# A change to a kernel

A Trainium2 kernel in raw Bass. Each change is traced through the code before it is run; then its result is given, and at the end why.

## The inputs

From the reference program:

~~~python
kernel_name = 'mk_cond_resid_d2_seqx_r4_b7c9f4'
_drawn_inputs = setup_inputs
def setup_inputs(seed: int=0):
    np.random.seed(seed)
    _w = jnp.asarray
    def _rec_inputs():
        import jax
        import jax.numpy as jnp
        _rk = jax.random.key(seed)
        x = -0.000125 + 0.9999 * jax.random.normal(jax.random.fold_in(_rk, 1), (32, 256, 256), jnp.float32)
        _lenS = 256 - jax.random.randint(jax.random.fold_in(_rk, 7), (32,), 0, max(1, 256 // 4) + 1, jnp.int32)
        _lenS2 = 256 - jax.random.randint(jax.random.fold_in(_rk, 8), (32,), 0, max(1, 256 // 4) + 1, jnp.int32)
        cond_1024 = 0.00782532 + 1.00527 * jax.random.normal(jax.random.fold_in(_rk, 11), (32, 256), jnp.float32)
        return (x, cond_1024)
    x, cond_1024 = _rec_inputs()
    def _L0_cond_setup():
        import jax, jax.numpy as jnp
        import numpy as np
        INV_SQRT2 = 0.7071067811865476
        key = jax.random.key(seed)
        k1, k2, k3, k4 = jax.random.split(key, 4)
        B, N, d = (8, 1024, 256)
        scale = 1.0 / np.sqrt(d)
        return {'v': jax.random.normal(k1, (B, N, d), dtype=jnp.float32), 'q_pool': jax.random.normal(k2, (B, d), dtype=jnp.float32), 'W1': jax.random.normal(k3, (d, d), dtype=jnp.float32) * scale, 'b1': jnp.zeros((d,), dtype=jnp.float32), 'W2': jax.random.normal(k4, (d, d), dtype=jnp.float32) * scale, 'b2': jnp.zeros((d,), dtype=jnp.float32)}
    _L0_cond_all = _L0_cond_setup()
    _L0_cond_in = {k: v for k, v in _L0_cond_all.items() if k in ('W1', 'b1', 'W2', 'b2')}
    del _L0_cond_all
    def _L1_cond_setup():
        import jax, jax.numpy as jnp
        import numpy as np
        N, T, D, H = (64, 128, 256, 256)
        key = jax.random.key(seed)
        k1, k2, k3, k4 = jax.random.split(key, 4)
        x = jax.random.normal(k1, (N, T, D), dtype=jnp.float32)
        h0 = jax.random.normal(k2, (N, H), dtype=jnp.float32)
        Wx = jax.random.normal(k3, (D, H), dtype=jnp.float32) / np.sqrt(D)
        Wh = jax.random.normal(k4, (H, H), dtype=jnp.float32) / np.sqrt(H)
        b = jnp.zeros((H,), dtype=jnp.float32)
        return {'x': x, 'h0': h0, 'Wx': Wx, 'Wh': Wh, 'b': b}
    _L1_cond_all = _L1_cond_setup()
    _L1_cond_in = {k: v for k, v in _L1_cond_all.items() if k in ('Wx', 'Wh', 'b')}
    del _L1_cond_all
    return {'x': x, 'cond_1024': cond_1024, 'L0_cond_W1': _L0_cond_in['W1'], 'L0_cond_b1': _L0_cond_in['b1'], 'L0_cond_W2': _L0_cond_in['W2'], 'L0_cond_b2': _L0_cond_in['b2'], 'L1_cond_Wx': _L1_cond_in['Wx'], 'L1_cond_Wh': _L1_cond_in['Wh'], 'L1_cond_b': _L1_cond_in['b']}
def setup_inputs(seed=0):
    import zlib
    import numpy as np
    out = dict(_drawn_inputs(seed))
    spreads = {'L0_cond_b1': (0.0, 0.8), 'L0_cond_b2': (0.0, 0.8), 'L1_cond_b': (0.0, 0.475)}
    factors = {}
    for name, (base, spread) in spreads.items():
        noise = np.random.default_rng([zlib.crc32(name.encode()), seed]).standard_normal(out[name].shape)
        drawn = base * np.exp(spread * noise) if base else spread * noise
        out[name] = jnp.asarray(drawn.astype(out[name].dtype))
    for name, factor in factors.items():
        out[name] = (out[name] * factor).astype(out[name].dtype)
    return out
~~~

## The kernel

This version passes the check below.

~~~python
from contextlib import ExitStack
import concourse.bass as bass
from concourse import mybir
F32 = mybir.dt.float32
BF16 = mybir.dt.bfloat16
F16 = mybir.dt.float16
ALU = mybir.AluOpType
ACT = mybir.ActivationFunctionType
AX = mybir.AxisListType.X
P = 128
DMA = 16
I32 = mybir.dt.int32
EXPONENT = 0x7F000000
def build(nc, x, w1_cond, w2, wx, wh, b_rows, out):
    CHUNKS, HALVES, N = x.shape[1:]
    D = HALVES * P
    B = w1_cond.shape[2] - D - 2
    CS = N // B
    T = CHUNKS * CS
    assert (B, D, T, CS) == (32, 256, 256, 16)
    BLOCKS = [(0, 0), (0, 1), (1, 1), (1, 0)]
    SPLIT = 3 * P
    with ExitStack() as ctx:
        def sb(name, shape, dt=F32):
            return ctx.enter_context(nc.sbuf_tensor(name, shape, dt))
        def sem(name):
            return ctx.enter_context(nc.semaphore(name))
        w1_t = sb("w1_t", [P, HALVES, D + B + 2])
        w2_t = sb("w2_t", [P, HALVES, D])
        wx_sb = sb("wx_sb", [P, HALVES, D])
        wh_floor = sb("wh_floor", [P, 1 + HALVES * D])
        wh_sb = wh_floor[:, 1:]
        half_b = sb("half_b", [P, HALVES, 2])
        ones = sb("ones", [P, P], BF16)
        small = sb("small", [P, P], BF16)
        largest = sb("largest", [P, 1])
        scale_t = sb("scale_t", [P, 1])
        unscale = sb("unscale", [P, 1])
        wh_a = sb("wh_a", [P, SPLIT], F16)
        wh_b = sb("wh_b", [P, SPLIT], F16)
        wh_last = sb("wh_last", [P, P])
        h0 = sb("h0", [P, HALVES, B])
        scales = sb("scales", [P, 256], BF16)
        gate_consts = sb("gate_consts", [P, 2])
        gate_terms = sb("gate_terms", [P, 2])
        b_parts = sb("b_parts", [P, D])
        z = sb("z", [P, HALVES, B])
        tanh_z = sb("tanh_z", [P, HALVES, B])
        silu2 = sb("silu2", [P, HALVES, B])
        g_t = sb("g_t", [P, HALVES, B])
        x1 = sb("x1", [P, CHUNKS, HALVES, N])
        h_t = sb("h_t", [P, CHUNKS, HALVES, N])
        h1 = sb("h1", [P, 2, HALVES, B], F16)
        h2 = sb("h2", [P, 2, HALVES, B], F16)
        banks = [[ctx.enter_context(nc.psum_tensor(f"banks_{s}{e}", [P, HALVES, 512], F32)) for e in range(2)]
                 for s in range(2)]
        bank = [[[b[:, m, :] for m in range(HALVES)] for b in slot] for slot in banks]
        pre = [[[b[:, 0:N // 2].rearrange("p (s b) -> p s b", b=B) for b in parity] for parity in slot]
               for slot in bank]
        scale_ps = bank[1][1][1][:, 256:257]
        COPIES = 4
        z_ps = [[bank[1][0][m][:, 256 + layer * P:256 + (layer + 1) * P].rearrange("p (n b) -> p n b", b=B)
                 for m in range(HALVES)] for layer in range(2)]
        b_loaded = sem("b_loaded")
        w1_loaded = [sem(f"w1_loaded_{k}") for k in range(HALVES)]
        w2_loaded = sem("w2_loaded")
        wx_loaded = sem("wx_loaded")
        wh_loaded = sem("wh_loaded")
        x_first_loaded = sem("x_first_loaded")
        x_loaded = [sem(f"x_loaded_{c}") for c in range(CHUNKS)]
        ones_ready = sem("ones_ready")
        half_b_ready = sem("half_b_ready")
        b_cleared = sem("b_cleared")
        b_ready = sem("b_ready")
        floor_ready = sem("floor_ready")
        small_ready = sem("small_ready")
        consts_ready = sem("consts_ready")
        largest_ready = sem("largest_ready")
        scale_product = sem("scale_product")
        unscale_ready = sem("unscale_ready")
        scale_ready = sem("scale_ready")
        h0_ready = sem("h0_ready")
        scales_ready = sem("scales_ready")
        terms_ready = sem("terms_ready")
        wh_a_ready = sem("wh_a_ready")
        wh_b_ready = sem("wh_b_ready")
        wh_last_ready = sem("wh_last_ready")
        z1_product = sem("z1_product")
        z2_product = sem("z2_product")
        z_ready = sem("z_ready")
        tanh_z1_ready = sem("tanh_z1_ready")
        tanh_z2_ready = sem("tanh_z2_ready")
        silu_ready = sem("silu_ready")
        g_ready = sem("g_ready")
        x1_ready = sem("x1_ready")
        pre_ready = [sem(f"pre_ready_{m}") for m in range(HALVES)]
        h1_ready = [sem(f"h1_ready_{m}") for m in range(HALVES)]
        h_ready = sem("h_ready")
        h2_ready = [sem(f"h2_ready_{m}") for m in range(HALVES)]
        out_ready = sem("out_ready")
        out_stored = sem("out_stored")
        STORES = [(c, 0, CS, (c + 1) * CS // 2) for c in range(CHUNKS - 1)]
        STORES += [(CHUNKS - 1, 0, 8, T // 2 - 4), (CHUNKS - 1, 8, 4, T // 2 - 2), (CHUNKS - 1, 12, 2, T // 2 - 1),
                   (CHUNKS - 1, 14, 2, T // 2)]
        FIRST = N // 2
        BIAS_AT = {7: (0, 0), 8: (0, 1), 11: (1, 0), 12: (1, 1)}
        def high_half(tile):
            return tile.bitcast(BF16).rearrange("p (n two) -> p n two", two=2)[:, :, 1]
        block = ctx.enter_context(nc.Block())
        @block.sync
        def _(sp):
            sp.dma_start(w1_t[:, 0, :], w1_cond[:, 0, :]).then_inc(w1_loaded[0], DMA)
            sp.dma_start(wh_sb, wh).then_inc(wh_loaded, DMA)
            sp.dma_start(w2_t[:], w2).then_inc(w2_loaded, DMA)
            sp.dma_start(x1[:, 0, :, 0:FIRST], x[:, 0, :, 0:FIRST]).then_inc(x_first_loaded, DMA)
            sp.dma_start(wx_sb[:], wx).then_inc(wx_loaded, DMA)
            sp.dma_start(x1[:, 0, :, FIRST:N], x[:, 0, :, FIRST:N]).then_inc(x_loaded[0], DMA)
            sp.wait_ge(w2_loaded, DMA)
            sp.wait_ge(wx_loaded, DMA)
            for c in range(1, CHUNKS):
                sp.dma_start(x1[:, c, :, :], x[:, c, :, :]).then_inc(x_loaded[c], DMA)
            for c, first, steps, count in STORES:
                sp.wait_ge(out_ready, count)
                cols = slice(first * B, (first + steps) * B)
                sp.dma_start(out[:, c, :, cols], h_t[:, c, :, cols]).then_inc(out_stored, DMA)
            sp.wait_ge(out_stored, DMA * len(STORES))
        @block.gpsimd
        def _(pool):
            nc.gpsimd.memset(b_parts[:], 0.0).then_inc(b_cleared, 1)
        @block.scalar
        def _(act):
            act.dma_start(w1_t[:, 1, :], w1_cond[:, 1, :]).then_inc(w1_loaded[1], DMA)
            act.wait_ge(b_cleared, 1)
            act.dma_start(b_parts[32:97:32, :], b_rows).then_inc(b_loaded, DMA)
            act.wait_ge(half_b_ready, 1)
            for m in range(HALVES):
                act.wait_ge(z1_product, m + 1)
                nc.scalar.activation(tanh_z[:, m, :], z_ps[0][m][:, 0, :], ACT.Tanh, bias=half_b[:, m, 0:1],
                                     scale=0.5).then_inc(tanh_z1_ready, 1)
                nc.scalar.activation(z[:, m, :], z_ps[0][m][:, 0, :], ACT.Identity, bias=w1_t[:, m, D + B:D + B + 1])\
                    .then_inc(z_ready, 1)
            act.wait_ge(unscale_ready, 1)
            unscale_reg = act.alloc_register("unscale_reg")
            act.reg_load(unscale_reg, unscale[0:1, 0:1].bitcast(I32))
            for m in range(HALVES):
                act.wait_ge(z2_product, m + 1)
                nc.scalar.activation(tanh_z[:, m, :], z_ps[1][m][:, 0, :], ACT.Tanh, bias=half_b[:, m, 1:2],
                                     scale=0.25).then_inc(tanh_z2_ready, 1)
            for t in range(T):
                c, s = t // CS, t % CS
                z_t = banks[c % 2][s % 2][:, :, s // 2 * B:(s // 2 + 1) * B]
                act.wait_ge(pre_ready[0], t + 1)
                if t < T - 1:
                    nc.scalar.activation(h1[:, t % 2, 0, :], z_t[:, 0, :], ACT.Tanh, scale=unscale_reg).then_inc(h1_ready[0], 1)
                act.wait_ge(pre_ready[1], t + 1)
                nc.scalar.activation(h_t[:, c, :, s * B:(s + 1) * B], z_t, ACT.Tanh,
                                     scale=unscale_reg).then_inc(h_ready, 1)
                if t < T - 1:
                    nc.scalar.activation(h1[:, t % 2, 1, :], z_t[:, 1, :], ACT.Tanh, scale=unscale_reg).then_inc(h1_ready[1], 1)
        @block.tensor
        def _(pe):
            def warm_up(n, into):
                for _ in range(n):
                    nc.tensor.matmul(into[:, 256:256 + P], ones[:], ones[:], start=True, stop=True)
            def gate_layer(layer, w_t, operand, product, loaded):
                for m in range(HALVES):
                    for k in range(HALVES):
                        if m == 0 and loaded:
                            pe.wait_ge(loaded[k], DMA)
                        done = nc.tensor.matmul(z_ps[layer][m], w_t[:, k, m * P:(m + 1) * P],
                                                operand[:, k, :].unsqueeze(1).to_broadcast([P, COPIES, B]),
                                                start=(k == 0), stop=(k == HALVES - 1))
                    done.then_inc(product, 1)
            def lay_bias(c, e, m, opens=True):
                nc.tensor.matmul(pre[c % 2][e][m], high_half(b_parts[:, m * P:(m + 1) * P]), scales[:],
                                 start=opens, stop=False, skip_group_check=True)
            def lay_input(i):
                c, part = i // 16, i // 8 % 2
                e, k, m = (i % 2, i // 4 % 2, i // 2 % 2) if part else (i // 4 % 2, i // 2 % 2, i % 2)
                steps = slice(part * CS // 4, (part + 1) * CS // 4)
                moving = x1[:, c, k, :].rearrange("p (s e b) -> p s e b", e=2, b=B)[:, steps, e, :]
                return nc.tensor.matmul(pre[c % 2][e][m][:, steps, :], wx_sb[:, k, m * P:(m + 1) * P], moving,
                                        start=False, stop=False, skip_group_check=True)
            def block_of(weights, k, m):
                at = BLOCKS.index((k, m)) * P
                return weights[:, at:at + P]
            def recur(t, m, weights, h_part, start=False, stop=False):
                s = t % CS
                return nc.tensor.matmul(pre[t // CS % 2][s % 2][m][:, s // 2, :], weights, h_part,
                                        start=start, stop=stop, skip_group_check=True)
            pe.wait_ge(ones_ready, 1)
            warm_up(23, bank[1][1][0])
            gate_layer(0, w1_t, w1_t[:, :, D:D + B], z1_product, w1_loaded)
            pe.wait_ge(small_ready, 1)
            pe.wait_ge(largest_ready, 1)
            nc.tensor.matmul(scale_ps, small[:], high_half(largest[:]), start=True, stop=True).then_inc(scale_product, 1)
            warm_up(8, bank[1][1][0])
            pe.wait_ge(w2_loaded, DMA)
            pe.wait_ge(silu_ready, 1)
            gate_layer(1, w2_t, silu2, z2_product, None)
            pe.wait_ge(wh_loaded, DMA)
            pe.wait_ge(h0_ready, 1)
            for m in range(HALVES):
                for k in range(HALVES):
                    recur(0, m, block_of(wh_sb, k, m), h0[:, k, :], start=(k == 0))
            pe.wait_ge(scales_ready, 2)
            pe.wait_ge(b_ready, 2)
            lay_bias(0, 0, 0, opens=False)
            lay_bias(0, 0, 1, opens=False)
            lay_bias(0, 1, 0)
            lay_bias(0, 1, 1)
            pe.wait_ge(wx_loaded, DMA)
            for m in range(HALVES):
                for k in range(HALVES):
                    pe.wait_ge(x1_ready, k + 1)
                    done = lay_input(2 * k + m)
                done.then_inc(pre_ready[m], 1)
            def fill(t):
                c, s = t // CS + 1, t % CS
                if c < CHUNKS and s in BIAS_AT:
                    lay_bias(c, *BIAS_AT[s])
                if t == 0:
                    for i in range(4, 8):
                        pe.wait_ge(x1_ready, i // 2 + 1)
                        lay_input(i)
                elif t + 7 < CHUNKS * CS:
                    i = t + 7
                    pe.wait_ge(x1_ready, (i // 4 * 2 + i % 2 if i // 8 % 2 else i // 2) + 1)
                    lay_input(i)
                if t >= T - 7:
                    warm_up(4, bank[0][0][0])
            for t in range(T):
                if t > 0:
                    h1_last, h2_last = h1[:, (t - 1) % 2, :, :], h2[:, (t - 1) % 2, :, :]
                    h_last = h_t[:, (t - 1) // CS, 1, (t - 1) % CS * B:((t - 1) % CS + 1) * B]
                    pe.wait_ge(h1_ready[0], t)
                    if t == 1:
                        pe.wait_ge(wh_a_ready, 1)
                        pe.wait_ge(wh_b_ready, 1)
                        pe.wait_ge(wh_last_ready, 1)
                    for m in range(HALVES):
                        for weights in (wh_a, wh_b):
                            recur(t, m, block_of(weights, 0, m), h1_last[:, 0, :])
                    pe.wait_ge(h_ready, t)
                    recur(t, 0, wh_last[:], h_last)
                    pe.wait_ge(h2_ready[0], t)
                    recur(t, 0, block_of(wh_a, 0, 0), h2_last[:, 0, :], stop=True).then_inc(pre_ready[0], 1)
                    recur(t, 1, block_of(wh_a, 0, 1), h2_last[:, 0, :])
                    pe.wait_ge(h1_ready[1], t)
                    for weights in (wh_a, wh_b):
                        recur(t, 1, block_of(weights, 1, 1), h1_last[:, 1, :])
                    pe.wait_ge(h2_ready[1], t)
                    recur(t, 1, block_of(wh_a, 1, 1), h2_last[:, 1, :], stop=True).then_inc(pre_ready[1], 1)
                fill(t)
        @block.vector
        def _(dve):
            def scale(p):
                c, part = p // 8, p // 4 % 2
                e, k = (p % 2, p // 2 % 2) if part else (p // 2 % 2, p % 2)
                if p == 0:
                    dve.wait_ge(x_first_loaded, DMA)
                if p % 8 == (0 if c else 4):
                    dve.wait_ge(x_loaded[c], DMA)
                steps = slice(part * CS // 4, (part + 1) * CS // 4)
                cols = x1[:, c, k, :].rearrange("p (s e b) -> p s e b", e=2, b=B)[:, steps, e, :]
                nc.vector.tensor_tensor(cols, cols, g_t[:, k, :].unsqueeze(1).to_broadcast([P, CS // 4, B]), ALU.mult)\
                    .then_inc(x1_ready, 1)
            def add_out(t):
                c, cols = t // CS, slice(t % CS * B, (t % CS + 2) * B)
                nc.vector.scalar_tensor_tensor(out=h_t[:, c, :, cols], in0=x1[:, c, :, cols], scalar=unscale[:],
                                               in1=h_t[:, c, :, cols], op0=ALU.mult, op1=ALU.add)\
                    .then_inc(out_ready, 1)
            nc.vector.memset(ones[:], 1.0).then_inc(ones_ready, 1)
            nc.vector.memset(small[:], 2.0 ** -12).then_inc(small_ready, 1)
            nc.vector.memset(wh_floor[:, 0:1], 2.0 ** -27).then_inc(floor_ready, 1)
            nc.vector.memset(gate_consts[:, 0:1], 0.5).then_inc(consts_ready, 1)
            nc.vector.memset(gate_consts[:, 1:2], 2.5).then_inc(consts_ready, 1)
            for k in range(HALVES):
                dve.wait_ge(w1_loaded[k], DMA)
            nc.vector.tensor_scalar(half_b[:], w1_t[:, :, D + B:], 0.5, None, ALU.mult).then_inc(half_b_ready, 1)
            dve.wait_ge(b_loaded, DMA)
            nc.vector.tensor_tensor(b_parts[64:97, :], b_parts[64:97, :], high_half(b_parts[64:97, :]), ALU.subtract)\
                .then_inc(b_ready, 1)
            dve.wait_ge(b_ready, 1)
            nc.vector.tensor_tensor(b_parts[96:97, :], b_parts[96:97, :], high_half(b_parts[96:97, :]), ALU.subtract)\
                .then_inc(b_ready, 1)
            dve.wait_ge(floor_ready, 1)
            dve.wait_ge(wh_loaded, DMA)
            nc.vector.tensor_reduce(largest[:], wh_floor[:, 0:1 + SPLIT], AX, ALU.max, apply_absolute_value=True)\
                .then_inc(largest_ready, 1)
            dve.wait_ge(z_ready, HALVES)
            dve.wait_ge(tanh_z1_ready, HALVES)
            nc.vector.scalar_tensor_tensor(out=silu2[:], in0=tanh_z[:], scalar=1.0, in1=z[:],
                                           op0=ALU.add, op1=ALU.mult).then_inc(silu_ready, 1)
            dve.wait_ge(scale_product, 1)
            nc.vector.tensor_scalar(unscale[:].bitcast(I32), scale_ps.bitcast(I32), EXPONENT, None,
                                    ALU.bitwise_and).then_inc(unscale_ready, 1)
            nc.vector.tensor_scalar(scale_t[:].bitcast(I32), scale_ps.bitcast(I32), EXPONENT, EXPONENT,
                                    ALU.bitwise_and, ALU.bitwise_xor).then_inc(scale_ready, 1)
            dve.wait_ge(scale_ready, 1)
            nc.vector.tensor_scalar(h0[:], w1_t[:, :, D:D + B], scale_t[:], None, ALU.mult).then_inc(h0_ready, 1)
            nc.vector.tensor_scalar(scales[:, 0:P], ones[:], scale_t[:], None, ALU.mult).then_inc(scales_ready, 1)
            nc.vector.tensor_scalar(scales[:, P:], ones[:], scale_t[:], None, ALU.mult).then_inc(scales_ready, 1)
            dve.wait_ge(consts_ready, 2)
            nc.vector.tensor_scalar(gate_terms[:], gate_consts[:], scale_t[:], None, ALU.mult).then_inc(terms_ready, 1)
            nc.vector.tensor_scalar(wh_a[:], wh_sb[:, 0:SPLIT], scale_t[:], None, ALU.mult).then_inc(wh_a_ready, 1)
            dve.wait_ge(terms_ready, 1)
            dve.wait_ge(tanh_z2_ready, HALVES)
            nc.vector.tensor_scalar(g_t[:], tanh_z[:], gate_terms[:, 0:1], gate_terms[:, 1:2], ALU.mult, ALU.add)\
                .then_inc(g_ready, 1)
            dve.wait_ge(g_ready, 1)
            for p in range(4):
                scale(p)
            nc.vector.tensor_scalar(wh_last[:], wh_sb[:, SPLIT:], scale_t[:], None, ALU.mult).then_inc(wh_last_ready, 1)
            dve.wait_ge(wh_a_ready, 1)
            nc.vector.scalar_tensor_tensor(out=wh_b[:], in0=wh_sb[:, 0:SPLIT], scalar=scale_t[:], in1=wh_a[:],
                                           op0=ALU.mult, op1=ALU.subtract).then_inc(wh_b_ready, 1)
            scale(4)
            for t in range(T):
                c, s = t // CS, t % CS
                cols = slice(s * B, (s + 1) * B)
                for m in range(HALVES if t < T - 1 else 0):
                    dve.wait_ge(h1_ready[1] if m else h_ready, t + 1)
                    nc.vector.tensor_tensor(h2[:, t % 2, m, :], h_t[:, c, m, cols], h1[:, t % 2, m, :],
                                            ALU.subtract).then_inc(h2_ready[m], 1)
                if t == 0:
                    scale(5)
                elif t % 2 == 1 and (t + 11) // 2 < 8 * CHUNKS:
                    scale((t + 11) // 2)
                elif t % 2 == 0:
                    add_out(t - 2)
            dve.wait_ge(h2_ready[1], T - 1)
            dve.wait_ge(h_ready, T)
            add_out(T - 2)
def kernel(**inputs):
    import numpy as np
    import concourse.bacc as bacc
    from concourse.bass_utils import run_bass_kernel_spmd
    def halves_apart(a):
        return np.asarray(a).reshape(2, P, -1).transpose(1, 0, 2)
    steps, features = inputs["x"].shape[1:]
    x = np.transpose(inputs["x"], (2, 1, 0)).reshape(2, P, steps // 16, -1)
    gate_b = np.stack([inputs["L0_cond_b1"], inputs["L0_cond_b2"]], axis=1)
    w1_cond = np.concatenate([np.transpose(inputs["L0_cond_W1"]), np.transpose(inputs["cond_1024"]), gate_b], axis=1)
    b = np.asarray(inputs["L1_cond_b"])
    wh = np.asarray(inputs["L1_cond_Wh"]).reshape(2, P, 2, P)
    laid = {
        "x": x.transpose(1, 2, 0, 3),
        "w1_cond": halves_apart(w1_cond),
        "w2": halves_apart(np.transpose(inputs["L0_cond_W2"])),
        "wx": halves_apart(inputs["L1_cond_Wx"]),
        "wh": np.concatenate([wh[0, :, 0], wh[0, :, 1], wh[1, :, 1], wh[1, :, 0]], axis=1),
        "b_rows": np.stack([b, b, b]),
    }
    nc = bacc.Bacc("TRN2", target_bir_lowering=False, num_devices=1)
    arrays, args = {}, []
    for name, a in laid.items():
        a = np.ascontiguousarray(a)
        arrays[f"in_{name}"] = a
        args.append(nc.dram_tensor(f"in_{name}", a.shape, mybir.dt.from_np(a.dtype), kind="ExternalInput").ap())
    args.append(nc.dram_tensor("out_dram", laid["x"].shape, F32, kind="ExternalOutput").ap())
    build(nc, *args)
    r = run_bass_kernel_spmd(nc, [arrays], core_ids=[0])
    made = r.results[0]["out_dram"].transpose(2, 0, 1, 3).reshape(features, steps, -1)
    return np.ascontiguousarray(np.transpose(made, (2, 1, 0)))
~~~

## The check

Each version is built for the chip and then run in the instruction-level simulator with its race detector on. The run must end, and the outputs must be finite and agree with the reference within bounds. A version can fail by a data race, a semaphore race, a deadlock, NaN or inf, wrong values, a read of memory that it has not written, or a refusal by the build. The simulator fills memory that was never written with NaN and refuses most reads of bytes that still belong to an earlier tile.

## Change 1, to the kernel above

~~~diff
--- before.py
+++ after.py
@@ -45,7 +45,9 @@
         gate_terms = sb("gate_terms", [P, 2])
         b_parts = sb("b_parts", [P, D])
         z = sb("z", [P, HALVES, B])
+        table_t = sb("table_t", [P, 1])
         tanh_z = sb("tanh_z", [P, HALVES, B])
+        tanh_z2 = sb("tanh_z2", [P, HALVES, B])
         silu2 = sb("silu2", [P, HALVES, B])
         g_t = sb("g_t", [P, HALVES, B])
         x1 = sb("x1", [P, CHUNKS, HALVES, N])
@@ -101,7 +103,7 @@
         out_stored = sem("out_stored")
         STORES = [(c, 0, CS, (c + 1) * CS // 2) for c in range(CHUNKS - 1)]
         STORES += [(CHUNKS - 1, 0, 8, T // 2 - 4), (CHUNKS - 1, 8, 4, T // 2 - 2), (CHUNKS - 1, 12, 2, T // 2 - 1),
-                   (CHUNKS - 1, 14, 2, T // 2)]
+                   (CHUNKS - 1, 14, 1, T // 2), (CHUNKS - 1, 15, 1, T // 2 + 1)]
         FIRST = N // 2
         BIAS_AT = {7: (0, 0), 8: (0, 1), 11: (1, 0), 12: (1, 1)}
         def high_half(tile):
@@ -132,6 +134,8 @@
             act.dma_start(w1_t[:, 1, :], w1_cond[:, 1, :]).then_inc(w1_loaded[1], DMA)
             act.wait_ge(b_cleared, 1)
             act.dma_start(b_parts[32:97:32, :], b_rows).then_inc(b_loaded, DMA)
+            act.wait_ge(consts_ready, 2)
+            nc.scalar.activation(table_t[:], gate_consts[:, 0:1], ACT.Tanh)
             act.wait_ge(half_b_ready, 1)
             for m in range(HALVES):
                 act.wait_ge(z1_product, m + 1)
@@ -144,8 +148,12 @@
             act.reg_load(unscale_reg, unscale[0:1, 0:1].bitcast(I32))
             for m in range(HALVES):
                 act.wait_ge(z2_product, m + 1)
-                nc.scalar.activation(tanh_z[:, m, :], z_ps[1][m][:, 0, :], ACT.Tanh, bias=half_b[:, m, 1:2],
+                nc.scalar.activation(tanh_z2[:, m, :], z_ps[1][m][:, 0, :], ACT.Tanh, bias=half_b[:, m, 1:2],
                                      scale=0.25).then_inc(tanh_z2_ready, 1)
+            act.wait_ge(wh_loaded, DMA)
+            act.wait_ge(scale_ready, 1)
+            nc.scalar.activation(wh_a[:], wh_sb[:, 0:SPLIT], ACT.Copy, scale=scale_t[:]).then_inc(wh_a_ready, 1)
+            nc.scalar.activation(wh_last[:], wh_sb[:, SPLIT:], ACT.Copy, scale=scale_t[:]).then_inc(wh_last_ready, 1)
             for t in range(T):
                 c, s = t // CS, t % CS
                 z_t = banks[c % 2][s % 2][:, :, s // 2 * B:(s // 2 + 1) * B]
@@ -162,15 +170,10 @@
             def warm_up(n, into):
                 for _ in range(n):
                     nc.tensor.matmul(into[:, 256:256 + P], ones[:], ones[:], start=True, stop=True)
-            def gate_layer(layer, w_t, operand, product, loaded):
-                for m in range(HALVES):
-                    for k in range(HALVES):
-                        if m == 0 and loaded:
-                            pe.wait_ge(loaded[k], DMA)
-                        done = nc.tensor.matmul(z_ps[layer][m], w_t[:, k, m * P:(m + 1) * P],
-                                                operand[:, k, :].unsqueeze(1).to_broadcast([P, COPIES, B]),
-                                                start=(k == 0), stop=(k == HALVES - 1))
-                    done.then_inc(product, 1)
+            def gate_pass(layer, k, m, w_t, operand, copies=COPIES):
+                return nc.tensor.matmul(z_ps[layer][m][:, 0:copies, :], w_t[:, k, m * P:(m + 1) * P],
+                                        operand[:, k, :].unsqueeze(1).to_broadcast([P, copies, B]),
+                                        start=(k == 0), stop=(k == HALVES - 1), skip_group_check=True)
             def lay_bias(c, e, m, opens=True):
                 nc.tensor.matmul(pre[c % 2][e][m], high_half(b_parts[:, m * P:(m + 1) * P]), scales[:],
                                  start=opens, stop=False, skip_group_check=True)
@@ -190,14 +193,24 @@
                                         start=start, stop=stop, skip_group_check=True)
             pe.wait_ge(ones_ready, 1)
             warm_up(23, bank[1][1][0])
-            gate_layer(0, w1_t, w1_t[:, :, D:D + B], z1_product, w1_loaded)
-            pe.wait_ge(small_ready, 1)
-            pe.wait_ge(largest_ready, 1)
-            nc.tensor.matmul(scale_ps, small[:], high_half(largest[:]), start=True, stop=True).then_inc(scale_product, 1)
-            warm_up(8, bank[1][1][0])
+            for m in range(HALVES):
+                for k in range(HALVES):
+                    if m == 0:
+                        pe.wait_ge(w1_loaded[k], DMA)
+                    done = gate_pass(0, k, m, w1_t, w1_t[:, :, D:D + B])
+                done.then_inc(z1_product, 1)
             pe.wait_ge(w2_loaded, DMA)
-            pe.wait_ge(silu_ready, 1)
-            gate_layer(1, w2_t, silu2, z2_product, None)
+            for k in range(HALVES):
+                pe.wait_ge(silu_ready, k + 1)
+                for m in range(HALVES):
+                    done = gate_pass(1, k, m, w2_t, silu2, copies=1 if k else COPIES)
+                    if k == HALVES - 1:
+                        done.then_inc(z2_product, 1)
+                if k == 0:
+                    pe.wait_ge(small_ready, 1)
+                    pe.wait_ge(largest_ready, 1)
+                    nc.tensor.matmul(scale_ps, small[:], high_half(largest[:]), start=True, stop=True)\
+                        .then_inc(scale_product, 1)
             pe.wait_ge(wh_loaded, DMA)
             pe.wait_ge(h0_ready, 1)
             for m in range(HALVES):
@@ -207,14 +220,14 @@
             pe.wait_ge(b_ready, 2)
             lay_bias(0, 0, 0, opens=False)
             lay_bias(0, 0, 1, opens=False)
-            lay_bias(0, 1, 0)
-            lay_bias(0, 1, 1)
             pe.wait_ge(wx_loaded, DMA)
             for m in range(HALVES):
                 for k in range(HALVES):
                     pe.wait_ge(x1_ready, k + 1)
                     done = lay_input(2 * k + m)
                 done.then_inc(pre_ready[m], 1)
+            lay_bias(0, 1, 0)
+            lay_bias(0, 1, 1)
             def fill(t):
                 c, s = t // CS + 1, t % CS
                 if c < CHUNKS and s in BIAS_AT:
@@ -265,8 +278,8 @@
                 cols = x1[:, c, k, :].rearrange("p (s e b) -> p s e b", e=2, b=B)[:, steps, e, :]
                 nc.vector.tensor_tensor(cols, cols, g_t[:, k, :].unsqueeze(1).to_broadcast([P, CS // 4, B]), ALU.mult)\
                     .then_inc(x1_ready, 1)
-            def add_out(t):
-                c, cols = t // CS, slice(t % CS * B, (t % CS + 2) * B)
+            def add_out(t, steps=2):
+                c, cols = t // CS, slice(t % CS * B, (t % CS + steps) * B)
                 nc.vector.scalar_tensor_tensor(out=h_t[:, c, :, cols], in0=x1[:, c, :, cols], scalar=unscale[:],
                                                in1=h_t[:, c, :, cols], op0=ALU.mult, op1=ALU.add)\
                     .then_inc(out_ready, 1)
@@ -284,34 +297,37 @@
             dve.wait_ge(b_ready, 1)
             nc.vector.tensor_tensor(b_parts[96:97, :], b_parts[96:97, :], high_half(b_parts[96:97, :]), ALU.subtract)\
                 .then_inc(b_ready, 1)
+            def silu(m):
+                dve.wait_ge(z_ready, m + 1)
+                dve.wait_ge(tanh_z1_ready, m + 1)
+                nc.vector.scalar_tensor_tensor(out=silu2[:, m, :], in0=tanh_z[:, m, :], scalar=1.0, in1=z[:, m, :],
+                                               op0=ALU.add, op1=ALU.mult).then_inc(silu_ready, 1)
+            silu(0)
             dve.wait_ge(floor_ready, 1)
             dve.wait_ge(wh_loaded, DMA)
             nc.vector.tensor_reduce(largest[:], wh_floor[:, 0:1 + SPLIT], AX, ALU.max, apply_absolute_value=True)\
                 .then_inc(largest_ready, 1)
-            dve.wait_ge(z_ready, HALVES)
-            dve.wait_ge(tanh_z1_ready, HALVES)
-            nc.vector.scalar_tensor_tensor(out=silu2[:], in0=tanh_z[:], scalar=1.0, in1=z[:],
-                                           op0=ALU.add, op1=ALU.mult).then_inc(silu_ready, 1)
+            silu(1)
             dve.wait_ge(scale_product, 1)
+            nc.vector.tensor_scalar(scale_t[:].bitcast(I32), scale_ps.bitcast(I32), EXPONENT, EXPONENT,
+                                    ALU.bitwise_and, ALU.bitwise_xor).then_inc(scale_ready, 1)
             nc.vector.tensor_scalar(unscale[:].bitcast(I32), scale_ps.bitcast(I32), EXPONENT, None,
                                     ALU.bitwise_and).then_inc(unscale_ready, 1)
-            nc.vector.tensor_scalar(scale_t[:].bitcast(I32), scale_ps.bitcast(I32), EXPONENT, EXPONENT,
-                                    ALU.bitwise_and, ALU.bitwise_xor).then_inc(scale_ready, 1)
             dve.wait_ge(scale_ready, 1)
             nc.vector.tensor_scalar(h0[:], w1_t[:, :, D:D + B], scale_t[:], None, ALU.mult).then_inc(h0_ready, 1)
+            dve.wait_ge(consts_ready, 2)
+            nc.vector.tensor_scalar(gate_terms[:], gate_consts[:], scale_t[:], None, ALU.mult).then_inc(terms_ready, 1)
             nc.vector.tensor_scalar(scales[:, 0:P], ones[:], scale_t[:], None, ALU.mult).then_inc(scales_ready, 1)
             nc.vector.tensor_scalar(scales[:, P:], ones[:], scale_t[:], None, ALU.mult).then_inc(scales_ready, 1)
-            dve.wait_ge(consts_ready, 2)
-            nc.vector.tensor_scalar(gate_terms[:], gate_consts[:], scale_t[:], None, ALU.mult).then_inc(terms_ready, 1)
-            nc.vector.tensor_scalar(wh_a[:], wh_sb[:, 0:SPLIT], scale_t[:], None, ALU.mult).then_inc(wh_a_ready, 1)
             dve.wait_ge(terms_ready, 1)
-            dve.wait_ge(tanh_z2_ready, HALVES)
-            nc.vector.tensor_scalar(g_t[:], tanh_z[:], gate_terms[:, 0:1], gate_terms[:, 1:2], ALU.mult, ALU.add)\
-                .then_inc(g_ready, 1)
-            dve.wait_ge(g_ready, 1)
-            for p in range(4):
-                scale(p)
-            nc.vector.tensor_scalar(wh_last[:], wh_sb[:, SPLIT:], scale_t[:], None, ALU.mult).then_inc(wh_last_ready, 1)
+            for m in range(HALVES):
+                dve.wait_ge(tanh_z2_ready, m + 1)
+                nc.vector.tensor_scalar(g_t[:, m, :], tanh_z2[:, m, :], gate_terms[:, 0:1], gate_terms[:, 1:2],
+                                        ALU.mult, ALU.add).then_inc(g_ready, 1)
+                dve.wait_ge(g_ready, m + 1)
+                scale(m)
+            scale(2)
+            scale(3)
             dve.wait_ge(wh_a_ready, 1)
             nc.vector.scalar_tensor_tensor(out=wh_b[:], in0=wh_sb[:, 0:SPLIT], scalar=scale_t[:], in1=wh_a[:],
                                            op0=ALU.mult, op1=ALU.subtract).then_inc(wh_b_ready, 1)
@@ -330,8 +346,9 @@
                 elif t % 2 == 0:
                     add_out(t - 2)
             dve.wait_ge(h2_ready[1], T - 1)
+            add_out(T - 2, steps=1)
             dve.wait_ge(h_ready, T)
-            add_out(T - 2)
+            add_out(T - 1, steps=1)
 def kernel(**inputs):
     import numpy as np
     import concourse.bacc as bacc
~~~

### Trace

1. The diff, hunk by hunk.
 - New SBUF tiles: `table_t` and `tanh_z2`.
 - `STORES`: the last entry splits into (15,14,1,128) and (15,15,1,129).
 - ACT: a Tanh of `gate_consts[:, 0:1]` into `table_t`. The layer-1 tanh goes to `tanh_z2`. ACT now writes `wh_a` and `wh_last`.
 - PE: `gate_layer` becomes `gate_pass`. Layer 1 runs k outermost, with waits on `silu_ready` k+1. The scale matmul moves between its passes, and `warm_up(8)` is gone.
 - PE: `lay_bias(0, 1, *)` moves after the first `pre_ready` increments.
 - DVE: `add_out` gains `steps`. `silu` splits per half. `scale_t` comes before `unscale`. `g_t` is made per half. The writes of `wh_a` and `wh_last` leave DVE.
 - DVE tail: `add_out(T - 2, steps=1)` runs before `wait_ge(h_ready, T)`, and `add_out(T - 1, steps=1)` runs after it.

2. New ACT work. `table_t` is written after `consts_ready` 2, which covers both memsets of `gate_consts`, and nobody reads it. The first `wh_a` activation waits on `wh_loaded` and `scale_ready` 1, the increment on the write of `scale_t`. `scale=scale_t[:]` is a [P,1] per-partition operand, legal on ScalarE, and the fp16 output goes to SBUF. The consumers wait: DVE on `wh_a_ready` 1 before `wh_b`, PE at t=1 on all three. Closed.

3. Semaphore counts. `silu_ready` reaches 2, from silu(0) then silu(1) on DVE. `g_ready` reaches 2. In the loop `add_out` runs at even t from 2 to 254, which is 127 increments, and the tail adds the 128th and 129th. Stores for chunk 15 wait on 124, 126, 127, 128 and 129. The 127th covers steps 252 and 253, the 128th covers 254 and the 129th covers 255. The columns match.

4. Does the order of the layer-1 passes make a cycle? PE's pass k=0 needs silu(0), which needs `z_ready` 1. The scale matmul needs `largest_ready`, issued by DVE after silu(0). Pass k=1 needs silu(1), which DVE issues before it waits on `scale_product`. ACT waits on `unscale_ready` only after all its layer-0 work. No cycle.

5. Do interleaved groups clear each other? `z_ps[1][0]` lies in bank[1][0][0] and `z_ps[1][1]` in bank[1][0][1], separate 2 KiB banks at columns 384 to 511. The scale matmul opens in bank[1][1][1]. Each group's start clears only its own bank. Pass k=1 with `copies=1` adds to columns 384 to 415, and ACT reads only `z_ps[1][m][:, 0, :]`. The values are sound.

6. Bank sharing between layer 0 and layer 1. `z_ps[0][1]` is at columns 256 to 383 of bank[1][0][1], and `z_ps[1][1]` is at columns 384 to 511 of that same bank. ACT for m=1 reads `z_ps[0][1]` twice, with tanh and Identity, after `z1_product` 2. The question is whether PE's first write to `z_ps[1][1]` follows those reads.
 - PE, layer 1, k=0: `pe.wait_ge(silu_ready, k + 1)` is a wait for 1. It then issues m=0 and immediately m=1.
 - silu(0) waits on `z_ready` 1 and `tanh_z1_ready` 1, both met by ACT's m=0 pair.
 - ACT then issues the m=1 tanh and Identity. PE has no wait on `z_ready` 2 or `tanh_z1_ready` 2 before `gate_pass(1, 0, 1, ...)`.
 - The old code had DVE wait on `z_ready` HALVES and `tanh_z1_ready` HALVES before the single silu increment, so every layer-1 write followed both halves' reads.

 The Trainium skill's page on PSUM states that a TensorE write and a ScalarE read in one bank and quadrant at once collide, even at disjoint columns. Both span 128 partitions. Timing makes it likely too: after `z_ready` 1 ACT has two activations left, with fixed costs of some 200 ns or more each, while DVE needs one short op before PE proceeds. Nothing orders the pair, so a bank conflict stands.

7. `w2_loaded` is waited on before layer 1, and `silu2[:, k, :]` is covered per half. `tanh_z` is no longer overwritten by layer 1, so silu(1) reading `tanh_z[:, 1, :]` is safe. Closed.

8. `scale_ps` is read by DVE twice, in bank[1][1][1]. PE's next writes to bank[1][1] are chunk-1 biases in `fill`, from t=11, long after `h0_ready`, `scales_ready` and others that DVE increments later. Ordered.

9. Moved `lay_bias(0, 1, m)`: it writes banks[0][1] while ACT at t=0 reads banks[0][0]. The banks differ. `fill(0)` adds inputs 4 to 7 at e=1, after the biases on the in-order PE. No column is accumulated before its opening. Closed.

10. `g_t` per half: scale(0) uses k=0 after `g_ready` 1, and scale(1) uses k=1 after `g_ready` 2. scale(2) and scale(3) follow. PE waits on `x1_ready` k+1, then 3 and 4. scale(4) still adds the fifth increment, and the indexes agree.

11. The tail. `add_out(254, steps=1)` overwrites `h_t` chunk 15, step 14, both halves. Who still reads that? At t=255 PE's `h_last` is `h_t[:, 254 // 16, 1, ...]`, step 254, half 1, used by `recur(t, 0, wh_last[:], h_last)` after `pe.wait_ge(h_ready, 255)`.
 - DVE at t=254 waited on `h_ready` 255 and `h1_ready[1]` 255, did the subtractions and `add_out(252)`. At t=255 it does nothing.
 - The tail wait `h2_ready[1]` 255 is met by DVE's own increment and says nothing of PE.
 - The `h_ready` 256 wait, which implies through `pre_ready` that PE's step-255 matmuls finished, now comes after this write.

 The write is therefore unordered with PE's read of the same bytes. In the loop, `add_out(t - 2)` runs behind `h_ready` t+1, so steps 0 to 253 are sound. Only the tail is exposed.

12. Weighing. The step 6 pair comes first in the run and likely overlaps in time; the step 11 pair is an unordered write after read at the end. Both are unordered accesses, so the forecast is a data race, met first at bank[1][0][1] between PE's layer-1 write and ACT's layer-0 reads. If that is not flagged, the `h_t` write in the tail falls in the same class.

Verdict before the run: it fails with a data race (chance of passing: 4 in 100).

### Result

The version failed with a data race.

~~~text
PsumBankConflict: PSUM bank conflict (core 0): Activation READ(banks_10) and the earlier PE WRITE(banks_10) both use PSUM bank 5, partitions 0-31, and nothing orders them: the earlier instruction is PE instruction #29 and engine Activation is only synchronized with PE instructions through #27.
Prior Instruction I-1456 :  PE Matmult out=[dt.float32@banks_10_set+896:[[1024, 128], [1, 128]]] in=[dt.float32@silu2_set:[[64, 128], [0, 4], [1, 32]], dt.float32@w2_t_set+128:[[512, 128], [1, 128]]] start_tensor_calc=True stop_tensor_calc=False tile_size=(128, 128) tile_position=(0, 0) 
Current Instruction I-131 : ACT Activation wait:S[z1_product]>=2 out=[dt.float32@tanh_z_set+32:[[64, 128], [1, 32]]] in=[dt.float32@banks_10_set+768:[[1024, 128], [1, 32]], dt.float32@half_b_set+2:[[4, 128], [1, 1]], 0.5, 0] func=ActivationFunctionType.Tanh  update:S[tanh_z1_ready]++1
~~~

## Trying a fix

Step 6 found it: the PE write at `banks_10_set+896` is `z_ps[1][1]`, and the Activation read at `+768`, behind `z1_product` 2, is `z_ps[0][1]`, both in PSUM bank 5. Step 11's unordered tail write of `h_t` needs its own wait too.

~~~diff
--- before.py
+++ after.py
@@ -204,4 +204,6 @@
                 pe.wait_ge(silu_ready, k + 1)
                 for m in range(HALVES):
+                    pe.wait_ge(z_ready, m + 1)
+                    pe.wait_ge(tanh_z1_ready, m + 1)
                     done = gate_pass(1, k, m, w2_t, silu2, copies=1 if k else COPIES)
                     if k == HALVES - 1:
@@ -347,4 +349,5 @@
                     add_out(t - 2)
             dve.wait_ge(h2_ready[1], T - 1)
+            dve.wait_ge(pre_ready[0], T)
             add_out(T - 2, steps=1)
             dve.wait_ge(h_ready, T)
~~~

PE now writes `z_ps[1][1]` only after both layer-0 reads of that bank. These need only `z1_product` 2, already issued, so no cycle arises. `pre_ready[0]` reaches 256 on a matmul after the last `wh_last` read, so the tail write is ordered as well. The remaining risk is a fault hidden behind the early stop, perhaps in the `ACT.Copy` with a tensor scale or the narrower second pass. Chance of passing: 88 in 100.

The patched version passed the check.

The pass confirms that the two bank waits suffice; the version was not run on a chip. The patch cures the fault. The m=0 waits add nothing, since `silu_ready` 1 already implies them. It gives up the overlap of ACT's m=1 layer-0 reads with PE's m=1 pass and the scale matmul behind it, which could be issued first. The `pre_ready[0]` wait, not run alone, is not proven by the run.

## Why change 1 failed

The deciding rule is from the Trainium skill's PSUM page: two engines may not use one PSUM bank and quadrant unordered, even at disjoint columns. Before the change, DVE's waits for `HALVES` on `z_ready` and `tanh_z1_ready`, ahead of its one `silu_ready` increment, protected the bank.

On hardware the result can be wrong if the accesses overlap: that page reports error 1004 and wrong data for colliding readers.

The trace in hindsight. The forecast was right, and step 6, which holds, decided it: one shared bank and the lost waits on both halves. Its timing estimate is a guess that the finding did not need.

The second fault, step 11, was not reported, since the run stopped at the first; the code bears it out. The patched version orders that write with `dve.wait_ge(pre_ready[0], T)` before `add_out(T - 2, steps=1)`. The increment to 256 sits on a matmul after the one that reads `h_last`, and the skill's TensorE page says that matmuls complete in program order.

To carry over. When one semaphore increment covering both halves is split per half, list every read the old full wait ordered, and check by PSUM bank and quadrant, not by column, what the consumer now writes after the first half alone.
